# A change to a kernel

A Trainium2 kernel in raw Bass. Each change is traced through the code before it is run; then its result is given, and at the end why.

## The inputs

From the reference program:

~~~python
kernel_name = 'mk_decoder_postln_d1_seqx_r8_e7f242'
~~~

The reference program's inputs, by name, type and shape:

~~~text
x: float32 [32, 128, 128]
ctx_1024: float32 [32, 77, 128]
L0_attn_Wq: float32 [128, 128]
L0_attn_bq: float32 [128]
L0_attn_Wk: float32 [128, 128]
L0_attn_bk: float32 [128]
L0_attn_Wv: float32 [128, 128]
L0_attn_bv: float32 [128]
L0_attn_Wo: float32 [128, 128]
L0_attn_bo: float32 [128]
L0_xattn_W_Q: float32 [16, 128, 64]
L0_xattn_W_K: float32 [16, 128, 64]
L0_xattn_W_V: float32 [16, 128, 64]
L0_xattn_W_O: float32 [1024, 128]
L0_ffn_Wr: float32 [128, 8]
L0_ffn_W1: float32 [8, 128, 512]
L0_ffn_b1: float32 [8, 512]
L0_ffn_W2: float32 [8, 512, 128]
L0_ffn_b2: float32 [8, 128]
~~~

## The kernel

This version passes the check below. Parts that the changes do not touch are left out, as marked.

~~~python
from collections import namedtuple
from contextlib import ExitStack
import concourse.bass as bass
from concourse import mybir
ALU = mybir.AluOpType
ACT = mybir.ActivationFunctionType
AX = mybir.AxisListType
F32 = mybir.dt.float32
F32R = mybir.dt.float32r
BF16 = mybir.dt.bfloat16
I32 = mybir.dt.int32
P = 128
B = 32
PAIRS = B // 2
KEYS = 77
HEADS = 16
DK = 64
HK = HEADS * KEYS
CH = -(-HK // P)
HKP = CH * P
# ... lines 21 to 27 left out
RING_BANKS = 4
PHASES = 4
KEYS_MAIN = 64
KEYS_REST = KEYS - KEYS_MAIN
REST = 8 * KEYS_REST
GROUPS = [(0, 4), (4, 8), (8, CH)]
# ... lines 34 to 51 stand in the diff
def runs(stage, q):
    if stage == "prep":
        return -1 <= q < PAIRS - 1
    if stage == "cross":
        return 0 <= q < PAIRS
    if stage == "post":
        return 1 <= q <= PAIRS
    if stage == "ahead":
        return q % 2 == 0 and -2 <= q < PAIRS - 2
    if stage == "main keys":
        return -2 <= q < PAIRS - 2
    if stage == "A first":
        return q == -1
    if stage == "A even":
        return q % 2 == 0 and 0 <= q < PAIRS - 2
    if stage == "A odd":
        return q % 2 == 1 and -1 <= q < PAIRS - 2
    if stage == "values":
        return q == -2 or 0 <= q < PAIRS - 1
    if stage == "rest first":
        return q == -2
    if stage == "rest 1":
        return q % PHASES == 1 and 1 <= q < PAIRS - 4
    if stage == "rest 2":
        return q % PHASES == 2 and -2 <= q < PAIRS - 4
    return False
UNITS = [units_of(phase) for phase in range(PHASES)]
SLOT = [{name: k for k, (name, _) in enumerate(units)} for units in UNITS]
A_SLOT = (0, 1, 0, 2)
At = namedtuple("At", "p first nth turn")
TOKENS = B * P
TOPK = max(4, -(-2 * TOKENS // E))
# ... lines 84 to 90 stand in the diff
FOUR = 0x40800000
NBIT = 21
def answer_shift(r):
    return 2 * (ROUNDS - 1 - r) - NBIT
# ... lines 95 to 97 left out
    v = FOUR << k & 0xFFFFFFFF if k >= 0 else FOUR >> -k
    return v - (1 << 32) if v >> 31 else v
def clip(n, most):
# ... lines 101 to 108 stand in the diff
    total = sum(runs(stage, q) for q in range(-2, at.first) for k, (_, stage) in enumerate(UNITS[q % PHASES])
                if k % RING_BANKS == bank)
    total += sum(runs(stage, at.first) for k, (_, stage) in enumerate(UNITS[phase][:SLOT[phase][name]])
                 if k % RING_BANKS == bank)
    if at.turn is not None:
        each = sum(runs(stage, q) for q in range(1, 1 + PHASES) for k, (_, stage) in enumerate(UNITS[q % PHASES])
                   if k % RING_BANKS == bank)
        total = each * at.turn + total
    return total
def by_act(c):
    return 2 if c == B // 4 - 1 else 4 - (c % 2 == 0)
def wait(eng, sem, count):
    if isinstance(count, int) and count <= 0:
        return
    eng.wait_ge(sem, count)
def wait_apart(eng, sem, count, passed):
    wait(eng, sem, count)
    if not isinstance(count, int):
        eng.sem_inc(passed, 1)
def attention_steps(eng, step):
    def at(p, first, nth, turn=None):
# ... lines 130 to 137 left out
def decoder_layer(nc, x, ctx_1024, ctx_rest, WqWkWo, Wv, bqkv, bo, W_Q, W_K, W_V, W_O, Wr, W1, b1, W2, b2, out):
    ctx = ExitStack()
    with ctx:
# ... lines 141 to 144 left out
        PS = ctx.enter_context(nc.psum_tensor("PS", [P, 8, 512], F32))
        ring = [PS[:, 3 + k, :] for k in range(RING_BANKS)]
        small = PS[:, 7, :]
        ident = sb("ident", [P, P])
        ones = sb("ones", [P, P])
        mhalf = sb("mhalf", [P, 2])
# ... lines 151 to 159 left out
        with ExitStack() as attention:
# ... lines 161 to 163 left out
            cT = [part(f"cT_{k}", [P, 4 * KEYS], F32R) for k in ("hi", "lo")]
# ... lines 165 to 177 left out
        cin = sb("cin", [P, 4 * KEYS])
        crin = sb("crin", [P, REST])
        crest = [sb(f"crest_{k}", [P, REST], F32R) for k in ("hi", "lo")]
# ... lines 181 to 196 left out
        x1 = [sb(f"x1_{k}", [P, 2, P]) for k in range(2)]
        x1T = sb("x1T", [P, 2, P])
        shared3 = sb("shared3", [P, FC * TOPK + TOKENS])
        A = shared3[:, 0:6 * HK].rearrange("p (b n) -> p b n", b=6)
        hid = shared3[:, 0:FC * TOPK].rearrange("p (c t) -> p c t", c=FC)
        landed = shared3[:, FC * TOPK:FC * TOPK + TOKENS].rearrange("p (b d) -> p b d", b=B)
        VO = [t.rearrange("p (e c d) -> p e c d", e=2, c=CH)
              for t in (VOeven[:, :], shared1[:, 0:2 * HKP])]
        pc = sb("pc", [P, 2, HK])
        onehot = pc[:, :, :].rearrange("p e n -> p (e n)")[:, 0:B * P // 2].bitcast(BF16).rearrange(
            "p (b s) -> p b s", b=B)
        pn = sb("pn", [P, 2, HKP])
        ye = pn[:, :, :].rearrange("p e n -> p (e n)")[:, 0:2 * TOPK].rearrange("p (b s d) -> p b s d", b=2, s=SB)
        pT = sb("pT", [P, 2, HKP])
# ... lines 211 to 214 left out
        crcp = sb("crcp", [P, 2, HEADS])
        r2 = sb("r2", [P, 2, P])
        st2 = sb("st2", [P, 2, 6])
        mv2 = sb("mv2", [P, 2, 2])
        ve2 = sb("ve2", [P, 2])
        rs2 = sb("rs2", [P, 2])
        x2 = [sb(f"x2_{k}", [P, 2, P]) for k in range(2)]
        x2T = sb("x2T", [P, 2, P])
# ... lines 223 to 241 left out
        before = sb("before", [P, P], BF16)
# ... lines 243 to 271 left out
        c_in = sem("c_in")
# ... lines 273 to 276 left out
        full = [sem(f"ring_full{k}") for k in range(RING_BANKS)]
        free = [sem(f"ring_free{k}") for k in range(RING_BANKS)]
        ct_hi = sem("ct_hi")
        ct_lo = sem("ct_lo")
        cmain_done = sem("cmain_done")
        passed_pool = sem("passed_pool")
        cr_in = sem("cr_in")
        cr_hi = sem("cr_hi")
# ... lines 285 to 289 left out
        s2_full = sem("s2_full")
# ... lines 291 to 294 left out
        crcp_done = sem("crcp_done")
        pn_done = sem("pn_done")
# ... lines 297 to 302 left out
        ln2_steps = sem("ln2_steps")
# ... lines 304 to 306 left out
        var2 = sem("var2")
        rstd2 = sem("rstd2")
        x1_done = sem("x1_done")
        x2_done = sem("x2_done")
        stored = [sem(f"stored{k}") for k in range(2)]
        passed_dve = sem("passed_dve")
        passed_sp = sem("passed_sp")
# ... lines 314 to 356 left out
        spread = [nc.dram_tensor(f"spread{e}", [TOKENS, P], F32, kind="Internal").ap() for e in range(E)]
        rest = nc.dram_tensor("rest", [PAIRS // PHASES, 2 * PHASES, HEADS, KEYS_REST, P], F32, kind="Internal").ap()
# ... lines 359 to 364 left out
        def ring_wait_copied(eng, at, name):
            wait(eng, free[bank_of(at, name)], fills_before(at, name) + 1)
# ... lines 367 to 369 left out
        SETUP_BANK = [0, 1, 2, 7, 0, 1, 2, 7, 0]
# ... lines 371 to 391 left out
        def head_copy(at, h, copy):
            name = ("A", h)
            odd = A_SLOT[(at.first // 2 * 2 + 3) % PHASES]
            if at.first % 2:
                odd = A_SLOT[(at.first + 2) % PHASES]
# ... lines 397 to 401 left out
        def halves_of(at, u, copy):
            to = VO[values_pair(at)]
            src = ring[bank_of(at, ("VO", u))]
            rows = slice(KEYS_MAIN * (u // 2), KEYS_MAIN * (u // 2 + 1))
            for e in range(2):
                copy(u, src[KEYS_MAIN * e:KEYS_MAIN * (e + 1), :],
                     to[rows, e, 4 * (u % 2):4 * (u % 2) + 4, :].rearrange("p c d -> p (c d)"), e == 1)
# ... lines 409 to 412 left out
        def _(sp):
            sp.dma_start(wheadsT[:, 2, :, :], W_V).then_inc(heads_in[2], 16)
            sp.dma_start(won[:, :, :], W_O).then_inc(wo_in, 16)
            sp.dma_start(cin[:, :], ctx_1024[0]).then_inc(c_in, 16)
            sp.dma_start(crin[:, :], ctx_rest[0]).then_inc(cr_in, 16)
# ... lines 418 to 422 left out
            def load(at, q):
                if not (isinstance(q, int) and q < 2):
                    wait_apart(sp, full[bank_of(at, "V")], fills_before(at, "V") + 1, passed_sp)
                    wait_apart(sp, xbo_done, at.p + 2, passed_sp)
                parity = at.first % 2
                sp.dma_start(xboth[1 - parity][:, :, :, :], x[q]).then_inc(x_in[1 - parity], 16)
            def load_contexts(at, n):
                wait_apart(sp, ct_lo, at.nth + 1, passed_sp)
                sp.dma_start(cin[:, :], ctx_1024[n]).then_inc(c_in, 16)
            def load_rest_keys(turn):
                wait_apart(sp, cr_lo, turn + 1, passed_sp)
                sp.dma_start(crin[:, :], ctx_rest[turn + 1]).then_inc(cr_in, 16)
            def store_rest(at, half):
                wait_apart(sp, free[bank_of(at, ("rest", 2 * half + 1))], fills_before(at, ("rest", 2 * half + 1)) + 1,
                           passed_sp)
                rows = first_rest[:, 2 * half:2 * half + 2, :] if at.first == -2 else stage[:, :, :]
                eight = rest[0 if at.first == -2 else at.turn + 1]
                for b in range(2 * PHASES):
                    sp.dma_start(eight[b, 8 * half:8 * half + 8, :, :].rearrange("h k d -> k h d"),
# ... lines 442 to 451 stand in the diff
                for e in range(2):
                    sp.dma_start(to[0:REST, e, 8:10, :], rest_pairs[q][:, e, :, :]).then_inc(rest_in[(at.first + 1) % 2], 16)
            def clear(q):
                for e in range(E):
                    sp.dma_start(to_clear[e][q], zeros[:, :]).then_inc(cleared, 16)
            def store(q, parity):
                wait_apart(sp, x2_done, 2 * q + 2, passed_sp)
                tab = table.rearrange("(t q e) d -> q t e d", e=2, t=P)
                sp.dma_start(tab[q, :, :, 0:P], x2[parity][:, :, :]).then_inc(stored[parity], 16)
            def step(at):
                p, first, nth, turn = at
# ... lines 463 to 474 stand in the diff
                    store(p - 1, 1 - parity)
                if runs("rest first", first):
                    store_rest(at, 0)
                if runs("rest 1", first):
                    store_rest(at, 0)
                if runs("rest 2", first):
# ... lines 481 to 485 left out
            for k in range(2):
                sp.wait_ge(stored[k], 16 * PAIRS // 2)
# ... lines 488 to 491 left out
            for e in range(E):
                sp.wait_ge(scattered[e % 2], 16 * SB * (e // 2 + 1))
                rows = spread[e].rearrange("(t b) d -> t b d", t=P)
                for c in range(B // 4):
                    if e:
                        sp.wait_ge(landed_added, B // 4 * (e - 1) + c + 1)
                    sp.dma_start(landed[:, 4 * c:4 * c + 4, :], rows[:, 4 * c:4 * c + 4, :]).then_inc(landed_in[c], 16)
# ... lines 499 to 514 left out
        def _(pool):
            pool.memset(ident[:, :], 0.0).then_inc(consts, 1)
# ... lines 517 to 520 left out
            pool.memset(mhalf[:, :], -0.5).then_inc(consts, 1)
# ... lines 522 to 547 left out
            def step(at):
                p, first, nth, turn = at
                parity = first % 2
                prep, cross = runs("prep", first), runs("cross", first)
                if first == -1:
                    setup_wait_copied(pool, FOLD)
                if prep:
                    wait(pool, x_in[1 - parity], 16 * (nth + 1))
                    for e in range(2):
                        i = pool.tensor_tensor(xbo[:, e, :], xin[1 - parity][:, e, :], wvo[:, 1, :], ALU.add)
                    i.then_inc(xbo_done, 1)
                def main_keys():
                    if parity == 0:
                        wait_apart(pool, ct_lo, nth + 2, passed_pool)
                    for k in range(2):
                        i = pool.tensor_copy(
# ... lines 564 to 589 stand in the diff
                if e == 0:
                    pool.wait_ge(gates_stored, 16)
                    for k in range(2):
                        pool.wait_ge(stored[k], 16 * PAIRS // 2)
# ... lines 594 to 599 left out
            def scatter(e):
                if e == 0:
                    pool.wait_ge(cleared, 16 * E * PAIRS)
# ... lines 603 to 616 left out
            def fin_last_batch(c):
                pool.wait_ge(fin_rstd, c + 1)
                b = 4 * c + 3
                pool.tensor_scalar(fin[:, b, :], fin[:, b, :], mvf[:, b, 0:1], rsf[:, b:b + 1],
                                   ALU.subtract, ALU.mult).then_inc(fin_pool, 1)
# ... lines 622 to 627 left out
            for c in range(B // 4):
# ... lines 629 to 631 left out
                pool.tensor_tensor(rsf[:, 4 * c:4 * c + 4], vef[:, 4 * c:4 * c + 4],
                                   mhalf[:, 0:1].to_broadcast([P, 4]), ALU.pow).then_inc(fin_rstd, 1)
# ... lines 634 to 636 left out
        def _(act):
# ... lines 638 to 652 left out
            def copy(at, name, dst, src):
                ring_wait_full(act, at, name)
                act.activation(dst, src, ACT.Copy).then_inc(free[bank_of(at, name)], 1)
            def step(at):
                p, first, nth, turn = at
                parity, phase = first % 2, first % PHASES
                def bank(name):
                    return ring[bank_of(at, name)]
                def cross_exp(e):
                    wait(act, s2_free, 2 * p + e + 1)
                    act.activation(pc[:, e, :], pc[:, e, :], ACT.Exp).then_inc(cexp_done, 1)
                def cross_pT(e):
                    for g, (a, b) in enumerate(GROUPS):
                        name = ("P2T", e, g)
                        rows = REST if a == 8 else P
                        copy(at, name, pT[0:rows, e, a * P:b * P], bank(name)[0:rows, 0:(b - a) * P])
                def logits_copy():
                    copy(at, "LG", logits[:, bass.ds(2 * (p - 1), 2), :].rearrange("p e n -> p (e n)"),
                         bank("LG")[:, 0:2 * E])
                def copy_half(u, src, dst, last):
# ... lines 673 to 676 left out
                    if last:
                        i.then_inc(free[bank_of(at, name)], 1)
                def values_copy(u):
                    if u not in VALUES_BY_DVE:
                        halves_of(at, u, copy_half)
                def heads_copy(a, b):
                    for h in early_heads(phase)[a:b]:
                        if h % 8 not in HEADS_BY_DVE:
                            head_copy(at, h, lambda name, dst, src: copy(at, name, dst, src))
                def self_exp():
                    wait(act, snb_done, p + 2)
                    for e in range(2):
                        act.activation(pself[:, e, :], small[:, e * P:(e + 1) * P], ACT.Exp, bias=snb[:, e:e + 1],
                                       scale=SELF_SCALE, accum_out=ssum[:, e:e + 1]).then_inc(sexp_done, 1)
                def self_pT():
                    wait(act, self_full, 4 * (p + 1) + 2)
                    act.activation(pselfT[:, :, :].rearrange("p e t -> p (e t)"), small[:, 0:2 * P],
                                   ACT.Copy).then_inc(self_free, 1)
                def rest_copy(u):
                    if u == 0 and first > 0:
                        wait(act, rest_out, 16 * 4 * PHASES * (turn + 1))
                    if u == 2 and first > 0:
                        wait(act, rest_out, 16 * 4 * PHASES * (turn + 1) + 16 * 2 * PHASES)
                    copy(at, ("rest", u), rest_half(at, u), bank(("rest", u))[0:REST, :])
# ... lines 701 to 712 stand in the diff
                                   bias=bcol[:, 0:1])
# ... lines 714 to 761 stand in the diff
                if first == -2:
                    set_up_units(FIRST, len(SETUP))
                if prep:
                    wait(act, self_full, 4 * (p + 1) + 4)
                    act.activation(x1T[:, :, :].rearrange("p e t -> p (e t)"), small[:, 0:2 * P],
                                   ACT.Copy).then_inc(self_free, 1)
# ... lines 768 to 772 left out
            act.activation(group[:, :], PS[:, 4, P:2 * P], ACT.Copy).then_inc(late_done, 1)
            act.wait_ge(late_full, 3)
            act.activation(b2b[:, :, :].rearrange("p (a b) d -> p a (b d)", a=2), PS[:, 5:7, :],
                           ACT.Copy).then_inc(late_done, 1)
            def copy_rows(e, h):
                act.wait_ge(xeT_full, 2 * e + h + 1)
                act.activation(xeT[:, 512 * h:512 * h + 512], PS[:, 3 + h, :], ACT.Copy).then_inc(xeT_done, 1)
# ... lines 780 to 796 left out
        def _(dve):
# ... lines 798 to 809 left out
            def set_up(dst, src, scale):
                if isinstance(dst, tuple):
                    dve.scalar_tensor_tensor(out=dst[1], in0=src, scalar=scale, in1=dst[0].bitcast(F32),
                                             op0=ALU.mult, op1=ALU.subtract).then_inc(setup_dve, 1)
# ... lines 814 to 828 left out
            def gates_shifted(a, z):
                link(dve.tensor_reduce(gmax[:, a:z], logits[:, a:z, :], AX.X, ALU.max))
                dve.tensor_tensor(gates[:, a:z, :], logits[:, a:z, :], gmax[:, a:z].unsqueeze(2).to_broadcast([P, z - a, E]),
                                  ALU.subtract).then_inc(g_sub, 1)
            def gates_divided(a, z):
                dve.wait_ge(g_exp, 1 if a == 0 else 2)
                link(dve.tensor_reduce(gsum[:, a:z], gates[:, a:z, :], AX.X, ALU.add))
                link(dve.reciprocal(grcp[:, a:z], gsum[:, a:z]))
                dve.tensor_tensor(gates[:, a:z, :], gates[:, a:z, :], grcp[:, a:z].unsqueeze(2).to_broadcast([P, z - a, E]),
                                  ALU.mult).then_inc(gates_done, 1)
            def step(at):
                p, first, nth, turn = at
                parity, phase = first % 2, first % PHASES
                def second_norm(q, e, par, earlier):
                    wait(dve, rstd2, 2 * q + e + 1)
                    wait(dve, stored[par], 16 * earlier)
                    dve.tensor_scalar(x2[par][:, e, :], r2[:, e, :], mv2[:, e, 0:1], rs2[:, e:e + 1],
                                      ALU.subtract, ALU.mult).then_inc(x2_done, 1)
# ... lines 847 to 850 left out
                def cross_sub(e):
                    wait(dve, cmax_done, 2 * p + e + 1)
                    s = PS[:, 0:3, :].rearrange("p a b -> p (a b)")[:, 0:HK].rearrange("p (h k) -> p h k", h=HEADS)
                    dve.tensor_tensor(pc[:, e, :].rearrange("p (h k) -> p h k", h=HEADS), s,
                                      cmax[:, e, :].unsqueeze(2).to_broadcast([P, HEADS, KEYS]),
                                      ALU.subtract).then_inc(s2_free, 1)
                def cross_sum(e):
                    wait(dve, cexp_done, 2 * p + e + 1)
                    dve.tensor_reduce(csum[:, e, :], pc[:, e, :].rearrange("p (h k) -> p h k", h=HEADS), AX.X,
# ... lines 860 to 875 stand in the diff
                    dve.reciprocal(srcp[:, :], ssum[:, :]).then_inc(srcp_done, 1)
                    wait(dve, srcp_done, p + 2)
                    wait(dve, xbo_done, p + 2)
                    wait(dve, self_full, 4 * (p + 1) + 3)
                    for e in range(2):
                        i = dve.scalar_tensor_tensor(out=r1[:, e, :], in0=small[:, e * P:(e + 1) * P],
                                                     scalar=srcp[:, e:e + 1], in1=xbo[:, e, :],
                                                     op0=ALU.mult, op1=ALU.add)
# ... lines 884 to 888 left out
                    wait_apart(dve, ln1_steps, 2 * (p + 1) + 1, passed_dve)
# ... lines 890 to 895 left out
                def copy(name, dst, src):
                    ring_wait_full(dve, at, name)
                    dve.tensor_copy(dst, src).then_inc(free[bank_of(at, name)], 1)
                def heads_copy(heads):
                    for h in heads:
                        if h % 8 in HEADS_BY_DVE:
                            head_copy(at, h, copy)
                def copy_half(u, src, dst, last):
                    name = ("VO", u)
                    if not last:
                        ring_wait_full(dve, at, name)
                    i = dve.tensor_copy(dst, src)
# ... lines 908 to 920 stand in the diff
                                      ALU.subtract).then_inc(ct_lo, 1)
                if first == -2 or runs("rest 1", first):
# ... lines 923 to 933 stand in the diff
                    dve.tensor_reduce(smax[:, :], small[:, 0:2 * P].rearrange("p (e k) -> p e k", e=2), AX.X,
# ... lines 935 to 963 stand in the diff
            gates_divided(B - 4, B)
            dve.wait_ge(gatesT_full, 1)
            link(dve.tensor_copy(gatesT[:, :], PS[:, 0, 0:2 * P]))
# ... lines 967 to 984 left out
            dve.tensor_scalar(thr8[:, :], ident[0:E, 0:E], cand[0:E, ROUNDS % 2, 3:4].bitcast(F32), None,
                              ALU.mult).then_inc(thr8_done, 1)
# ... lines 987 to 993 left out
            def slots(a, z):
                dve.wait_ge(prefix_full, 1 if a == 0 else 2)
                earlier, whole = [PS[:, 4, 2 * B * k:2 * B * (k + 1)] if a == 0 else PS[:, 2 + k, 2 * B * a:2 * B * z]
# ... lines 997 to 1009 left out
            def one_hots(e):
# ... lines 1011 to 1016 left out
                dve.tensor_scalar(tokens[:, :, :, 1], hot8[:, :, :], pcol[:, 0:1], None, ALU.mult).then_inc(tokens_done, 1)
# ... lines 1018 to 1111 left out
        def _(pe):
            pe.wait_ge(consts, 2)
            def keep_warm(n, bank=7):
                for _ in range(n):
                    pe.matmul(PS[:, bank, 0:P], ones[:, :], ones[:, :], start=True, stop=True)
            keep_warm(WARM["first"])
            pe.wait_ge(consts, 4)
            def set_up_unit(k):
# ... lines 1120 to 1124 left out
                bank = PS[:, SETUP_BANK[k], :]
# ... lines 1126 to 1147 left out
            def step(at):
                p, first, nth, turn = at
                parity, phase = first % 2, first % PHASES
                def unit(name):
                    ring_wait_free(pe, at, name)
                    return ring[bank_of(at, name)]
                def done(i, name):
                    i.then_inc(full[bank_of(at, name)], 1)
# ... lines 1156 to 1159 left out
                def heads(which):
                    hi, lo = [t[:, :] for t in cT]
                    for h in which:
                        name = ("A", h)
                        done(products(unit(name)[:, 0:4 * KEYS],
                                      ((MT[0][:, h, :], hi), (MT[0][:, h, :], lo), (MT[1][:, h, :], hi))), name)
                def values(u):
                    hi, lo = [t[:, values_pair(at), :] for t in cmain]
                    h = 8 * (u % 2) + u // 2
                    n_hi, n_lo = [t[:, h:h + 7:2, :] for t in NN]
                    name = ("VO", u)
                    done(products(unit(name), ((hi, n_hi), (lo, n_hi), (hi, n_lo))), name)
                def rest_values(u):
                    hi, lo = [t[:, :] for t in crest]
                    n_hi, n_lo = [t[:, 4 * u:4 * u + 4, :].rearrange("p h d -> p (h d)") for t in NN]
                    name = ("rest", u)
                    done(products(unit(name)[0:REST, :], ((hi, n_hi), (lo, n_hi), (hi, n_lo))), name)
                def cross_scores(e):
                    wait(pe, s2_free, 2 * p + e)
                    for n in range(3):
# ... lines 1180 to 1187 stand in the diff
                        for c in range(a, b):
# ... lines 1189 to 1195 stand in the diff
                    if e == 0:
# ... lines 1197 to 1203 stand in the diff
                    bank = unit("LG")
                    ring_wait_copied(pe, at, "x2T")
                    for e in range(2):
                        i = pe.matmul(bank[:, e * E:(e + 1) * E], x2T[:, e, :], wr[:, :], start=True, stop=True)
                    done(i, "LG")
                def self_scores():
                    wait(pe, self_free, 3 * (p + 1))
                    ring_wait_copied(pe, at, "QK")
# ... lines 1212 to 1214 left out
                def self_transposes():
                    wait(pe, sexp_done, 2 * (p + 1) + 2)
                    for e in range(2):
                        i = pe.transpose(small[:, e * P:(e + 1) * P], pself[:, e, :], ident[:, :])
                    i.then_inc(self_full, 1)
                def self_values():
                    wait(pe, self_free, 3 * (p + 1) + 1)
                    for e in range(2):
                        i = pe.matmul(small[:, e * P:(e + 1) * P], pselfT[:, e, :], vs[:, e, :], start=True, stop=True)
                    i.then_inc(self_full, 1)
                prep, cross, post = runs("prep", first), runs("cross", first), runs("post", first)
                alone = first == PAIRS - 1
                ahead = runs("A even", first) or runs("A odd", first)
                mine = early_heads(phase)
# ... lines 1229 to 1234 stand in the diff
                    for j in range(2):
                        i = pe.matmul(bank[:, j * 2 * P:(j + 1) * 2 * P], wT[:, j, :],
                                      xT[1 - parity].rearrange("p e t -> p (e t)"), start=True, stop=True)
                    done(i, "QK")
                    bank = unit("V")
                    if first == -1:
                        setup_wait_copied(pe, FOLD)
                    for e in range(2):
# ... lines 1243 to 1260 stand in the diff
                if cross:
                    keep_warm(14 if alone else 0)
                    cross_scores(1)
# ... lines 1264 to 1282 stand in the diff
                        rest_values(u)
                if runs("rest 1", first):
                    wait(pe, cr_lo, turn + 2)
                    rest_values(0)
                    rest_values(1)
# ... lines 1288 to 1310 stand in the diff
                    pe.wait_ge(route_in, 16 * 3)
                if prep:
                    wait(pe, x1_done, 2 * (p + 1) + 2)
# ... lines 1314 to 1321 stand in the diff
                        if j % RING_BANKS == k)
                pe.wait_ge(free[k], n)
            pe.wait_ge(consts, CONSTS)
            pe.transpose(PS[:, 4, P:2 * P], groupf[:, :], ident[:, :]).then_inc(late_full, 1)
# ... lines 1326 to 1339 left out
            def prefix(a, z):
                pe.wait_ge(taken_done, 1 if a == 0 else 2)
                t = taken[:, a:z, :, :].rearrange("p e a b -> p (e a b)")
                earlier, whole = [PS[:, 4, 2 * B * k:2 * B * (k + 1)] if a == 0 else PS[:, 2 + k, 2 * B * a:2 * B * z]
# ... lines 1344 to 1419 left out
def laid_out(inputs):
# ... lines 1421 to 1423 left out
    heads = {name: a[f"L0_xattn_{name}"].reshape(HEADS // 2, 2, P, DK).transpose(1, 3, 0, 2).reshape(P, HEADS // 2, P)
# ... lines 1425 to 1459 left out
~~~

## The check

Each version is built for the chip and then run in the instruction-level simulator with its race detector on. The run must end, and the outputs must be finite and agree with the reference within bounds. A version can fail by a data race, a semaphore race, a deadlock, NaN or inf, wrong values, a read of memory that it has not written, or a refusal by the build. The simulator fills memory that was never written with NaN and refuses most reads of bytes that still belong to an earlier tile. The race detector takes semaphore waits and drains, with what follows from them, as order. Queue order serves between TensorE's matmuls and transposes, except in the row-tile case below; on another engine it does not order a compute instruction's write after an earlier compute instruction's read, whatever the distance. It also counts as data races, when nothing orders them, two engines on one PSUM bank and 32-partition quadrant, reads included; two matmuls from different row tiles of one tiling mode into one bank and quadrant; and two Pool instructions in which different Q7 cores both read or both write the same 16 partitions, the cores being counted from each operand's start partition. A wait on an engine's compute instruction covers its earlier compute instructions. Most reads of SBUF or PSUM bytes last written under another tensor's name are refused, padding included.

## Change 1, to the kernel above

~~~diff
--- before.py
+++ after.py
@@ -34,18 +34,18 @@
 def early_heads(phase):
     return range(0, 8) if phase % 2 == 0 else range(8, 16)
 def units_of(phase):
-    units = [("QK", "prep"), ("V", "prep"), ("x2T", "post")]
-    units += [(("VO", u), "values") for u in range(4)] + [("LG", "post")]
+    units = [(("P2T", 1, g), "post") for g in range(3)]
+    units += [("QK", "prep"), ("V", "prep"), (("AV2", 1), "post")]
+    units += [(("VO", u), "values") for u in range(4)]
     if phase == 3:
         units += [(("A", h), "A first") for h in range(8)]
     heads = [(("A", h), "A even" if phase % 2 == 0 else "A odd") for h in early_heads(phase)]
-    units += heads[0:6]
+    units += [(("P2T", 0, g), "cross") for g in range(3)] + [("x2T", "post")]
+    units += heads[0:2] + [(("AV2", 0), "cross")] + heads[2:8] + [("LG", "post")]
     if phase == 2:
         units += [(("rest", u), "rest first") for u in range(2)]
     if phase in (1, 2):
         units += [(("rest", u), "rest 1" if phase == 1 else "rest 2") for u in range(2 * phase - 2, 2 * phase)]
-    units += [(("P2T", 0, g), "cross") for g in range(3)] + heads[6:8] + [(("AV2", 0), "cross")]
-    units += [(("P2T", 1, g), "cross") for g in range(3)] + [(("AV2", 1), "cross")]
     while len(units) % RING_BANKS:
         units.append((("none", len(units)), None))
     return units
@@ -84,7 +84,7 @@
 SB = TOPK // P
 NONE = float(TOKENS)
 VALUES_BY_DVE = (1,)
-HEADS_BY_DVE = (4, 5)
+HEADS_BY_DVE = (6, 7)
 LAST_BY_POOL = (1, 3, 5)
 WARM = {"first": 50, "products": 20}
 ROUNDS = 15
@@ -101,8 +101,6 @@
     return max(0, min(n, most)) if isinstance(n, int) else n
 def bank_of(at, name):
     return SLOT[at.first % PHASES][name] % RING_BANKS
-def step_before(at):
-    return At(at.p - 1, at.first - 1, None, at.turn)
 def fills_before(at, name):
     bank = bank_of(at, name)
     phase = at.first % PHASES
@@ -442,10 +440,9 @@
                                  rows[KEYS_REST * b:KEYS_REST * (b + 1), :, :].rearrange("k u (h d) -> k (u h) d", d=P)
                                  ).then_inc(rest_out, 16)
             def load_rest(at):
-                earlier = step_before(at)
                 q = at.p + 1
                 if at.first > 0:
-                    wait_apart(sp, full[bank_of(earlier, ("AV2", 1))], fills_before(earlier, ("AV2", 1)) + 1, passed_sp)
+                    wait_apart(sp, full[bank_of(at, ("AV2", 1))], fills_before(at, ("AV2", 1)) + 1, passed_sp)
                 stored_groups = (at.first + 1) // PHASES + 1 + (0 if at.turn is None else at.turn)
                 wait_apart(sp, rest_out, 16 * 4 * PHASES * stored_groups, passed_sp)
                 to = VO[(at.first + 1) % 2]
@@ -463,12 +460,12 @@
                 parity, steady = first % 2, turn is not None
                 if steady and first == 1:
                     load_rest_keys(turn)
-                if runs("prep", first):
-                    load_rest(at)
                 if steady or p + 3 < PAIRS:
                     load(at, p + 3)
                 if parity == 1 and (steady or p + 3 < PAIRS):
                     load_contexts(at, nth + 1)
+                if runs("prep", first):
+                    load_rest(at)
                 if runs("cross", first):
                     clear(p)
                 if runs("post", first):
@@ -564,26 +561,29 @@
                             cmain[k][:, parity, :].rearrange("p (e k) -> p e k", e=2),
                             cT[k][:, :].rearrange("p (b k) -> p b k", b=4)[:, 2 * parity:2 * parity + 2, 0:KEYS_MAIN])
                     i.then_inc(cmain_done, 1)
-                if first < 0:
+                def divided(e):
+                    wait(pool, crcp_done, 2 * p + e + 1)
+                    for at_pn, a, b in ((0, 0, KEYS_MAIN), (HEADS * KEYS_MAIN, KEYS_MAIN, KEYS)):
+                        i = pool.tensor_tensor(
+                            pn[:, e, at_pn:at_pn + HEADS * (b - a)].rearrange("p (h k) -> p h k", h=HEADS),
+                            pc[:, e, :].rearrange("p (h k) -> p h k", h=HEADS)[:, :, a:b],
+                            crcp[:, e, :].unsqueeze(2).to_broadcast([P, HEADS, b - a]), ALU.mult)
+                    i.then_inc(pn_done, 1)
+                def second_power(q, e):
+                    wait(pool, var2, 2 * q + e + 1)
+                    pool.tensor_tensor(rs2[:, e:e + 1], ve2[:, e:e + 1], mhalf[:, 0:1], ALU.pow).then_inc(rstd2, 1)
+                if cross:
+                    divided(0)
+                if runs("post", first):
+                    second_power(p - 1, 1)
+                if runs("main keys", first):
                     main_keys()
-                if cross:
-                    for e in range(2):
-                        if e == 1 and runs("main keys", first):
-                            main_keys()
-                        wait(pool, crcp_done, 2 * p + e + 1)
-                        for at_pn, a, b in ((0, 0, KEYS_MAIN), (HEADS * KEYS_MAIN, KEYS_MAIN, KEYS)):
-                            i = pool.tensor_tensor(
-                                pn[:, e, at_pn:at_pn + HEADS * (b - a)].rearrange("p (h k) -> p h k", h=HEADS),
-                                pc[:, e, :].rearrange("p (h k) -> p h k", h=HEADS)[:, :, a:b],
-                                crcp[:, e, :].unsqueeze(2).to_broadcast([P, HEADS, b - a]), ALU.mult)
-                        i.then_inc(pn_done, 1)
                 if prep:
                     wait(pool, var1, p + 2)
                     pool.tensor_tensor(rs1[:, :], ve1[:, :], mhalf[:, :], ALU.pow).then_inc(rstd1, 1)
                 if cross:
-                    for e in range(2):
-                        wait(pool, var2, 2 * p + e + 1)
-                        pool.tensor_tensor(rs2[:, e:e + 1], ve2[:, e:e + 1], mhalf[:, 0:1], ALU.pow).then_inc(rstd2, 1)
+                    divided(1)
+                    second_power(p, 0)
             attention_steps(pool, step)
             def gather(e, first=0, end=SB):
                 pool.wait_ge(idx_done, e + 1)
@@ -701,12 +701,8 @@
                 prep, cross, post = runs("prep", first), runs("cross", first), runs("post", first)
                 values = runs("values", first)
                 heads = runs("A even", first) or runs("A odd", first)
-                if runs("ahead", first):
-                    wait(act, c_in, 16 * (nth + 2))
-                    act.activation(cT[0][:, :], cin[:, :], ACT.Copy).then_inc(ct_hi, 1)
-                if first == -2 or runs("rest 1", first):
-                    wait(act, cr_in, 16 if first == -2 else 16 * (turn + 2))
-                    act.activation(crest[0][:, :], crin[:, :], ACT.Copy).then_inc(cr_hi, 1)
+                if post:
+                    cross_pT(1)
                 if prep:
                     ring_wait_full(act, at, "QK")
                     act.activation(qT[:, :, :].rearrange("p e t -> p (e t)"), bank("QK")[:, 0:2 * P], ACT.Identity,
@@ -714,48 +710,41 @@
                     act.activation(kT[:, :, :].rearrange("p e t -> p (e t)"), bank("QK")[:, 2 * P:4 * P], ACT.Identity,
                                    bias=bcol[:, 1:2]).then_inc(free[bank_of(at, "QK")], 1)
                     copy(at, "V", vs[:, :, :].rearrange("p e t -> p (e t)"), bank("V")[:, 0:2 * P])
-                if post:
-                    copy(at, "x2T", x2T[:, :, :].rearrange("p e t -> p (e t)"), bank("x2T")[:, 0:2 * P])
-                if values:
-                    values_copy(0)
                 if cross:
                     cross_exp(0)
+                if runs("ahead", first):
+                    wait(act, c_in, 16 * (nth + 2))
+                    act.activation(cT[0][:, :], cin[:, :], ACT.Copy).then_inc(ct_hi, 1)
+                if first == -2 or runs("rest 1", first):
+                    wait(act, cr_in, 16 if first == -2 else 16 * (turn + 2))
+                    act.activation(crest[0][:, :], crin[:, :], ACT.Copy).then_inc(cr_hi, 1)
                 if values:
-                    values_copy(1)
-                    values_copy(2)
-                    values_copy(3)
-                if post:
-                    logits_copy()
-                if prep and not cross:
+                    for u in range(4):
+                        values_copy(u)
+                if prep:
                     self_exp()
+                if first == -1:
                     self_pT()
-                if first == -1:
                     for h in range(8):
                         if h not in HEADS_BY_DVE:
                             head_copy(at, h, lambda name, dst, src: copy(at, name, dst, src))
-                if heads:
-                    heads_copy(0, 2)
-                if prep and cross:
-                    self_exp()
-                if heads:
-                    heads_copy(2, 4)
-                if cross:
-                    cross_exp(1)
-                if heads:
-                    heads_copy(4, 6)
-                for u in range(4):
-                    if runs("rest first", first) or (runs("rest 1", first) and u < 2) or (runs("rest 2", first) and u > 1):
-                        rest_copy(u)
-                if prep and cross:
-                    self_pT()
                 if cross:
                     if first == 0:
                         act.wait_ge(rest_out, 16 * 4 * PHASES)
                     cross_pT(0)
+                if prep and cross:
+                    self_pT()
+                if cross:
+                    cross_exp(1)
+                if post:
+                    copy(at, "x2T", x2T[:, :, :].rearrange("p e t -> p (e t)"), bank("x2T")[:, 0:2 * P])
                 if heads:
-                    heads_copy(6, 8)
-                if cross:
-                    cross_pT(1)
+                    heads_copy(0, 8)
+                if post:
+                    logits_copy()
+                for u in range(4):
+                    if runs("rest first", first) or (runs("rest 1", first) and u < 2) or (runs("rest 2", first) and u > 1):
+                        rest_copy(u)
                 if first == PAIRS - 1:
                     act.wait_ge(g_sub, 1)
                     act.activation(gates[:, 0:B - 4, :], gates[:, 0:B - 4, :], ACT.Exp).then_inc(g_exp, 1)
@@ -860,16 +849,16 @@
                                       ALU.add).then_inc(csum_done, 1)
                     wait(dve, csum_done, 2 * p + e + 1)
                     dve.reciprocal(crcp[:, e, :], csum[:, e, :]).then_inc(crcp_done, 1)
-                def second_stats(e):
+                def second_stats(q, e, par):
                     name = ("AV2", e)
                     ring_wait_full(dve, at, name)
-                    dve.tensor_tensor(r2[:, e, :], ring[bank_of(at, name)][:, 0:P], x1[parity][:, e, :],
+                    dve.tensor_tensor(r2[:, e, :], ring[bank_of(at, name)][:, 0:P], x1[par][:, e, :],
                                       ALU.add).then_inc(free[bank_of(at, name)], 1)
                     ring_wait_copied(dve, at, name)
                     dve.bn_stats(st2[:, e, :], r2[:, e, :]).then_inc(ln2_steps, 1)
-                    wait_apart(dve, ln2_steps, 4 * p + 2 * e + 1, passed_dve)
+                    wait_apart(dve, ln2_steps, 4 * q + 2 * e + 1, passed_dve)
                     dve.bn_aggr(mv2[:, e, :], st2[:, e, :]).then_inc(ln2_steps, 1)
-                    wait(dve, ln2_steps, 4 * p + 2 * e + 2)
+                    wait(dve, ln2_steps, 4 * q + 2 * e + 2)
                     dve.tensor_scalar(ve2[:, e:e + 1], mv2[:, e, 1:2], EPS, None, ALU.add).then_inc(var2, 1)
                 def first_norm():
                     wait(dve, sexp_done, 2 * (p + 1) + 2)
@@ -908,13 +897,10 @@
                     if last:
                         i.then_inc(free[bank_of(at, name)], 1)
                 prep, cross, post = runs("prep", first), runs("cross", first), runs("post", first)
-                if post:
-                    second_norm(p - 1, 1, 1 - parity, nth - 1)
-                if first == PAIRS:
-                    gates_divided(0, B - 4)
                 if cross:
                     cross_max(0)
                     cross_sub(0)
+                    cross_sum(0)
                 if runs("ahead", first):
                     wait(dve, ct_hi, nth + 2)
                     dve.tensor_tensor(cT[1][:, :], cin[:, :], cT[0][:, :].bitcast(F32),
@@ -923,11 +909,9 @@
                     wait(dve, cr_hi, 1 if first == -2 else turn + 2)
                     dve.tensor_tensor(crest[1][:, :], crin[:, :], crest[0][:, :].bitcast(F32),
                                       ALU.subtract).then_inc(cr_lo, 1)
-                if runs("values", first):
-                    for u in VALUES_BY_DVE:
-                        halves_of(at, u, copy_half)
+                if post:
+                    second_stats(p - 1, 1, 1 - parity)
                 if cross:
-                    cross_sum(0)
                     cross_max(1)
                 if prep:
                     wait(dve, self_full, 4 * (p + 1) + 1)
@@ -935,29 +919,37 @@
                                       ALU.max).then_inc(smax_done, 1)
                     wait(dve, smax_done, p + 2)
                     dve.tensor_scalar(snb[:, :], smax[:, :], -SELF_SCALE, None, ALU.mult).then_inc(snb_done, 1)
+                if runs("values", first):
+                    for u in VALUES_BY_DVE:
+                        halves_of(at, u, copy_half)
+                if post:
+                    second_norm(p - 1, 1, 1 - parity, nth - 1)
+                if first == PAIRS:
+                    gates_divided(0, B - 4)
                 if cross:
                     cross_sub(1)
                 if first == -1:
                     heads_copy(range(8))
-                if runs("A even", first) or runs("A odd", first):
-                    heads_copy(early_heads(phase))
                 if first == -2:
                     set_up_units(FIRST, len(SETUP))
                 if cross:
                     cross_sum(1)
                 if prep:
                     first_norm()
+                if first == PAIRS - 1:
+                    ring_wait_copied(dve, At(PAIRS - 2, PAIRS - 2, None, None), "LG")
+                    gates_shifted(0, B - 4)
+                if cross:
+                    second_stats(p, 0, parity)
+                if prep:
                     wait(dve, rstd1, p + 2)
                     for e in range(2):
                         dve.tensor_scalar(x1[1 - parity][:, e, :], r1[:, e, :], mv1[:, e, 0:1], rs1[:, e:e + 1],
                                           ALU.subtract, ALU.mult).then_inc(x1_done, 1)
-                if first == PAIRS - 1:
-                    ring_wait_copied(dve, At(PAIRS - 2, PAIRS - 2, None, None), "LG")
-                    gates_shifted(0, B - 4)
                 if cross:
-                    second_stats(0)
                     second_norm(p, 0, parity, nth - parity)
-                    second_stats(1)
+                if runs("A even", first) or runs("A odd", first):
+                    heads_copy(early_heads(phase))
             attention_steps(dve, step)
             ring_wait_copied(dve, At(PAIRS, PAIRS, PAIRS // 2, None), "LG")
             gates_shifted(B - 4, B)
@@ -1180,8 +1172,8 @@
                         a, b = n * 512, min((n + 1) * 512, HK)
                         i = pe.matmul(PS[:, n, 0:b - a], x1T[:, e, :], A[:, 2 * A_SLOT[phase] + e, a:b], start=True, stop=True)
                     i.then_inc(s2_full, 1)
-                def cross_pT(e):
-                    wait(pe, pn_done, 2 * p + e + 1)
+                def cross_pT(q, e):
+                    wait(pe, pn_done, 2 * q + e + 1)
                     for g, (a, b) in enumerate(GROUPS):
                         name = ("P2T", e, g)
                         bank = unit(name)
@@ -1189,7 +1181,7 @@
                             n, rows = (c * P, P) if c < 8 else (8 * P + (c - 8) * REST, REST)
                             i = pe.transpose(bank[0:rows, (c - a) * P:(c - a + 1) * P], pn[:, e, n:n + rows], ident[:, :])
                         done(i, name)
-                def cross_out(e):
+                def cross_out(e, par):
                     name = ("AV2", e)
                     bank = unit(name)
                     ring_wait_copied(pe, at, ("P2T", e, 2))
@@ -1197,7 +1189,7 @@
                         wait(pe, rest_in[parity], 32 * (nth + 1 - parity))
                     for c in range(CH):
                         rows = P if c < 8 else REST
-                        i = pe.matmul(bank[:, 0:P], pT[0:rows, e, c * P:(c + 1) * P], VO[parity][0:rows, e, c, :],
+                        i = pe.matmul(bank[:, 0:P], pT[0:rows, e, c * P:(c + 1) * P], VO[par][0:rows, e, c, :],
                                       start=(c == 0), stop=(c == CH - 1))
                     done(i, name)
                 def router():
@@ -1229,6 +1221,9 @@
                 if cross:
                     wait(pe, self_free, 3 * p + 3)
                     cross_scores(0)
+                if post:
+                    keep_warm(10 if first == PAIRS else 0)
+                    cross_pT(p - 1, 1)
                 if prep:
                     bank = unit("QK")
                     wait(pe, x_in[1 - parity], 16 * (nth + 1))
@@ -1243,18 +1238,10 @@
                         i = pe.matmul(bank[:, e * P:(e + 1) * P], xT[1 - parity][:, e, :], wvo[:, 0, :], start=True, stop=True)
                     done(i, "V")
                 if post:
-                    wait(pe, x2_done, 2 * (p - 1) + 2)
-                    bank = unit("x2T")
-                    for e in range(2):
-                        i = pe.transpose(bank[:, e * P:(e + 1) * P], x2[1 - parity][:, e, :], ident[:, :])
-                    done(i, "x2T")
+                    cross_out(1, 1 - parity)
                 if first == -2:
                     for k in range(FIRST):
                         setup_wait_copied(pe, k)
-                if runs("values", first):
-                    wait(pe, cmain_done, 1 if first == -2 else p + 2)
-                    values(0)
-                    values(1)
                 if first == -1:
                     setup_wait_copied(pe, IN_SMALL)
                     self_scores()
@@ -1264,19 +1251,39 @@
                 if prep and cross:
                     self_scores()
                 if runs("values", first):
-                    values(2)
-                    values(3)
-                if post:
-                    router()
+                    wait(pe, cmain_done, 1 if first == -2 else p + 2)
+                    for u in range(4):
+                        values(u)
                 if first == -1:
                     for k in range(FIRST, len(SETUP)):
                         setup_wait_copied(pe, k)
                     self_transposes()
                     heads(range(8))
+                    self_values()
+                if cross:
+                    keep_warm(6 if alone else 0)
+                    cross_pT(p, 0)
+                if prep and cross:
+                    self_transposes()
+                if post:
+                    wait(pe, x2_done, 2 * (p - 1) + 2)
+                    bank = unit("x2T")
+                    for e in range(2):
+                        i = pe.transpose(bank[:, e * P:(e + 1) * P], x2[1 - parity][:, e, :], ident[:, :])
+                    done(i, "x2T")
                 if runs("A even", first):
                     wait(pe, ct_lo, nth + 2)
                 if ahead:
-                    heads(mine[0:6])
+                    heads(mine[0:2])
+                if prep and cross:
+                    self_values()
+                if cross:
+                    keep_warm(10 if alone else 0)
+                    cross_out(0, parity)
+                if ahead:
+                    heads(mine[2:8])
+                if post:
+                    router()
                 if runs("rest first", first):
                     pe.wait_ge(cr_lo, 1)
                     for u in range(4):
@@ -1288,23 +1295,6 @@
                 if first > 0 and runs("rest 2", first):
                     rest_values(2)
                     rest_values(3)
-                if prep and cross:
-                    self_transposes()
-                if cross:
-                    keep_warm(6 if alone else 0)
-                    cross_pT(0)
-                if first == -1:
-                    self_values()
-                if ahead:
-                    heads(mine[6:7])
-                if prep and cross:
-                    self_values()
-                if ahead:
-                    heads(mine[7:8])
-                if cross:
-                    keep_warm(10 if alone else 0)
-                    cross_out(0)
-                    cross_pT(1)
                 if first == -2:
                     for k in range(FIRST, len(SETUP)):
                         set_up_unit(k)
@@ -1314,8 +1304,6 @@
                     for e in range(2):
                         i = pe.transpose(small[:, e * P:(e + 1) * P], x1[1 - parity][:, e, :], ident[:, :])
                     i.then_inc(self_full, 1)
-                if cross:
-                    cross_out(1)
             attention_steps(pe, step)
             for k in range(RING_BANKS):
                 n = sum(runs(stage, q) for q in range(-2, PAIRS + 1) for j, (_, stage) in enumerate(UNITS[q % PHASES])
~~~

### Trace

1. The diff in order.
- units_of: new ring order; P2T e=1 and AV2 e=1 become "post" units, P2T e=0 moves ahead of the heads.
- HEADS_BY_DVE becomes (6, 7). step_before is removed.
- load_rest: waits for AV2 e=1 of its own step, and is issued after load and load_contexts.
- Pool: divided(e) and second_power(q, e); touches pn, rs2, pn_done, rstd2.
- ACT: cross_pT(1) first; the other copies are reordered (cT, VO, A, pT, x2T, logits).
- DVE: second_stats takes (q, e, par); heads_copy(early_heads(phase)) moves to the end of the step; values, x1 and norms are reordered.
- PE: cross_pT(q, e) and cross_out(e, par); the second half of pair p-1 runs in step p.

2. Does PE issue match the slots? At phase 1: P2T1 takes 0-2, QK 3, V 4, AV2-1 5, VO 6-9, P2T0 10-12, x2T 13, heads[0:2] 14-15, AV2-0 16, heads[2:8] 17-22, LG 23, rest 24-25, padding 26-27. PE calls cross_pT(p - 1, 1), QK, V, cross_out(1, ...), values, cross_pT(p, 0), x2T, heads(mine[0:2]), cross_out(0), heads(mine[2:8]), router, rest. The two orders agree, and the counts in fills_before follow from the same list.

3. Is there a cycle in a middle step? PE P2T1 needs pn_done 2p, which Pool's divided(1) gave last step. ACT copies P2T1 first, so cross_out(1) proceeds. DVE does cross_sub(0), cross_sum(0) (ACT's cross_exp(0) follows only QK and V), then second_stats of AV2-1. Pool's divided(0) needs crcp_done 2p+1, then second_power(p - 1, 1) feeds second_norm and x2T. ACT's cross_exp(1) needs cross_sub(1), which comes after cross_max(1) and the scores. PE heads at slot 20, bank 0, need AV2-0 freed by second_stats(p, 0), which follows first_norm; first_norm needs self_values, issued before cross_out(0). Every need points backwards; no cycle appears.

4. May Pool overwrite pn[:, 1] while PE transposes it in step p? divided(1) waits for crcp_done 2p+2, from cross_sum(1), which waits for cexp_done from cross_exp(1). ACT issued that after `cross_pT(1)`, whose copies waited on full for the P2T1 transposes. Ordered. For pc[:, 1], DVE's cross_sub(1) comes after second_stats(p - 1, 1), which waits on AV2-1 full, behind PE's pn_done 2p. Ordered too.

5. VO: cross_out(1, 1 - parity) reads the same half that step p's values refill. The refilling copies wait on full of VO units that PE issues after cross_out(1), and load_rest waits for full of AV2-1. The x1 rows that second_stats(p - 1, 1) reads are rewritten later in the same DVE step, after DVE itself waits via ring_wait_copied on that read. Both close.

6. Next the moved head copies. Which pair consumes them? In head_copy, `if at.first % 2: odd = A_SLOT[(at.first + 2) % PHASES]`, so in odd step q the odd pair is q+2, and the even pair is q+1. Its slot is A_SLOT even, 0. The destination lines are partly left out, but heads 8-15 are computed only by "A odd" units, so pair q+1 must obtain heads 8..15 from step q, at its very next step. cross_scores reads `A[:, 2 * A_SLOT[phase] + e, a:b]` with n = 2 covering columns 1024..1231; head 15 is columns 1155..1231 and head 14 is 1078..1154.

7. What makes PE wait for those copies before cross_scores(0) in step q+1? Heads 14 and 15 are DVE's, since h % 8 is 6 or 7. The printed waits are `wait(pe, self_free, 3 * p + 3)` and, in cross_scores, `wait(pe, s2_free, 2 * p + e)`.
- self_free comes from ACT's x1T copy at the end of step q. That waits on self_full of the x1 transposes, which wait on x1_done. DVE now issues x1_done before second_norm(p, 0) and before the final `heads_copy(early_heads(phase))`. In the old order the copies came earlier than x1, so x1_done covered them; now it does not.
- s2_free 2p ends at cross_sub(1) of step q, again earlier than the heads.

8. Could a ring wait supply the order? Take the start, q = -1, phase 3. With eight "A first" units, P2T0 is 18-20, x2T 21, heads[0:2] 22-23, AV2-0 24, heads[2:8] 25-30, LG 31. Head 14 sits at 29 (bank 1), head 15 at 30 (bank 2). Post does not run at -1, so there is no router. PE's remaining work is x1's transposes. Step 0 then begins with cross_scores(0), before any unit() call; s2_free's count is 0 and returns at once. self_free is 3, from x1T. Neither DVE copy is waited for.

Middle trip, q = 5, phase 1: head 14 at 21 (bank 1), head 15 at 22 (bank 2). rest(1) at 25, bank 1, waits for head 14's copy. Nothing later in step 5 refills bank 2; slot 2 of step 6 is P2T(1, 2), issued after cross_scores(0). So head 15 stays unordered. At q = 13 the "A odd" rule q < 14 still holds, for pair 14, where the rest 1 unit no longer runs, so both heads are open. Between `mine = early_heads(phase)` and cross_scores(0) the print and the hunk show only `if cross:` and the wait on self_free, so no wait on the head copies stands between.

9. Does ACT supply the missing link? Its last waits before x1T are x2T, its own heads, LG and rest units; none waits on DVE's free increments for bank 2 or for the last heads. cross_scores(1) is different: s2_free 2p+1 is cross_sub(0) of the next step, later in DVE's program, so e = 1 is covered. Even heads (A even, step q) are needed first at q+2, with that cover in between.

10. The SBUF bytes of A in heads 14-15 are therefore written by DVE and read by PE with nothing ordering them. The Trainium skill (the big picture) says engines run in parallel and synchronise only through semaphores, so queue timing does not help. A possible alternative is a first-use read at step 0 of unwritten A columns, giving a NaN or an unwritten read. That depends on DVE being late by second_norm plus two copies, while PE must still transpose x1 and ACT must copy it; the missing order itself holds on every schedule.

11. Weighing: slots, cycle, pn, pc, VO and x1 close. The fault that is certain is the unordered pair at A, first met at step 0's cross_scores(0) against DVE's copies of heads 14 and 15 from step -1. The forecast is a data race.

Verdict before the run: it fails with a data race (chance of passing: 7 in 100).

### Result

The version failed with a data race.

~~~text
RaceCondition: Single-core race (core 0)
READ(shared3) without proper synchronization with prior op WRITE(shared3) which is DVE instruction #43, but this READ is only synchronized with DVE instructions through #42.
Prior Instruction I-2442 : DVE TensorCopy wait:S[ring_full1]>=6 out=[dt.float32@shared3_set+1078:[[8192, 128], [1232, 4], [1, 77]]] in=[dt.float32@PS_set+2048:[[4096, 128], [1, 308]]]  update:S[ring_free1]++1
Current Instruction I-4120 :  PE Matmult out=[dt.float32@PS_set+1024:[[4096, 128], [1, 208]]] in=[dt.float32@shared3_set+1024:[[8192, 128], [1, 208]], dt.float32@x1T_set:[[256, 128], [1, 128]]] start_tensor_calc=True stop_tensor_calc=True tile_size=(128, 128) tile_position=(0, 0)  update:S[s2_full]++1
~~~

## Trying a fix

Steps 7 and 8 found it. Column 1078 is 14 * 77, head 14; `ring_full1>=6` is its slot 29 in step -1. The matmul from column 1024, count 208, is `cross_scores(0)` with n = 2. `x1_done` must again cover both DVE copies, so they belong before x1.

~~~diff
--- before.py
+++ after.py
@@ -942,4 +942,6 @@
                 if cross:
                     second_stats(p, 0, parity)
+                if runs("A even", first) or runs("A odd", first):
+                    heads_copy(early_heads(phase))
                 if prep:
                     wait(dve, rstd1, p + 2)
@@ -949,6 +951,4 @@
                 if cross:
                     second_norm(p, 0, parity, nth - parity)
-                if runs("A even", first) or runs("A odd", first):
-                    heads_copy(early_heads(phase))
             attention_steps(dve, step)
             ring_wait_copied(dve, At(PAIRS, PAIRS, PAIRS // 2, None), "LG")
~~~

Every A step also runs prep, so `x1_done`, the x1 transposes, the x1T copy and `self_free` now follow both head copies. The new risk is a cycle: heads 6 and 7 of a group need AV2-0 freed, but `second_stats(p, 0)` still comes first, and PE issues those heads before its wait on `x1_done`. Ring order and counts stay unchanged. A later race in left-out lines remains possible; passing is likely. Chance of passing: 80 in 100.

The patched version passed the check.

The run confirms that the move orders both DVE copies; the patched version was not run on a chip. It cures the fault: the copies again stand before `x1_done`, in every A step, so head 15 is mended too. "must again cover" is too strong: a PE wait on the copies' own `free` counts would also order them. Given up is the copies' place at the end of DVE's step: x1 now waits for them.

## Why change 1 failed

The rule is that a read on one engine of what another engine wrote needs a chain of semaphore waits that ends at or after the write. It comes from the check's message, and the Trainium skill's big-picture page agrees: engines synchronise only through semaphores, and unsynchronised access to one memory is a real hazard.

Before the change the head copies stood ahead of x1 in DVE's step, so the wait on `self_free` covered them without naming them; after it they stood behind x1, outside that cover. On a chip, PE could therefore multiply stale or unwritten columns.

The trace in hindsight. The forecast was right, on the reported cause. Steps 6 to 8 decided it and hold.

Step 3 has one false phrase: "ACT's cross_exp(0) follows only QK and V". In a middle step `cross_pT(1)` stands before them on ACT, as the same step says elsewhere; no cycle follows. Step 10 has another: at step -1 `cross` is false, so no second_norm stands between x1 and the head copies, and a first-use read at step 0 needs DVE to be late by the two copies alone.

Step 6 noted that head_copy's destination is partly left out; the message settles it for head 14. Step 10's doubt about NaN is settled for the checker, which reported a race. The races at head 15, and at steps 5 and 13, were not reported by themselves; the patched version orders those copies as well, and it passed.

To carry over. When copies move past the instruction whose increment starts the consumer's wait chain, follow that chain back to the producer and see whether it still ends at or after the copies, above all where the consumer reads them in the very next step.
